# A change to a kernel

A Trainium2 kernel in raw Bass. Each change is traced through the code before it is run; then its result is given, and at the end why.

## The inputs

From the reference program:

~~~python
kernel_name = 'mk_decoder_preln_d2_seqx_r8_ce5e76'
~~~

The reference program's inputs, by name, type and shape:

~~~text
x: float32 [4, 256, 256]
ctx_512: float32 [4, 256, 64]
L0_attn_w_project: float32 [768, 256]
L0_attn_w_out: float32 [256, 256]
L0_xattn_W_k: float32 [64, 64]
L0_xattn_b_k: float32 [64]
L0_xattn_ln_gamma: float32 [256]
L0_xattn_ln_beta: float32 [256]
L0_ffn_w1: float32 [1024, 256]
L0_ffn_w2: float32 [1024, 256]
L0_ffn_w3: float32 [256, 1024]
L1_attn_Wq: float32 [256, 256]
L1_attn_Wk: float32 [256, 64]
L1_attn_Wv: float32 [256, 64]
L1_attn_Wproj: float32 [256, 256]
L1_xattn_Wq: float32 [2048, 256]
L1_xattn_w_kc_q: float32 [16, 128, 192]
L1_xattn_w_kc_kv: float32 [16, 128, 64]
L1_xattn_W_qr: float32 [16, 192, 64]
L1_xattn_W_kr: float32 [16, 64, 64]
L1_xattn_Wo: float32 [256, 2048]
L1_ffn_gate_w: float32 [32, 256]
L1_ffn_gate_bias: float32 [32]
L1_ffn_w1: float32 [32, 256, 128]
L1_ffn_w2: float32 [32, 128, 256]
L1_ffn_w3: float32 [32, 256, 128]
L1_ffn_shared_gate: float32 [256, 256]
L1_ffn_shared_up: float32 [256, 256]
L1_ffn_shared_down: float32 [256, 256]
~~~

## The kernel

This version passes the check below. Parts that the changes do not touch are left out, as marked.

~~~python
from contextlib import ExitStack
import concourse.bass as bass
# ... lines 3 to 8 stand in the diff
AX = mybir.AxisListType
P = 128
D = 256
NB = 4
SEQ = 256
KD = D // P
NT = NB * SEQ // P
NH = 16
HD = D // NH
PAIRS = NH // 2
# ... lines 19 to 22 left out
DC = 64
CQ = 192
HC = CQ // 2
# ... lines 26 to 28 left out
EG = NE // NG
FE = 128
FS = 256
CAP = 2 * (2 * 128 * TOPK // NE)
EC = 8
NC = NE // EC
SLOTS = EC * CAP
KS = SLOTS // P
STAGES = 6
class Steps:
    def __init__(self, eng, sem):
        self.eng, self.sem, self.done, self.shift = eng, sem, 0, 0
    def mark(self, ins):
        ins.then_inc(self.sem, 1)
        self.done += 1
    def wait(self):
        self.eng.wait_ge(self.sem, self.shift + self.done)
    def wait_apart(self, scrap):
        self.wait()
        self.eng.memset(scrap, 0.0)
    def loop(self, i, first, per):
        self.shift, self.done, self.first, self.per = i * per + first, 0, first, per
    def end(self, count, name):
# ... lines 52 to 60 stand in the diff
        def sb(name, shape, dt=F32):
# ... lines 62 to 67 stand in the diff
        ident_h = sb("ident_h", [P, P], BF16)
        causal = sb("causal", [P, P])
        causal_h = sb("causal_h", [P, P], BF16)
        head_rows = sb("head_rows", [P, 8])
        ones = sb("ones", [P, P])
        halfneg = sb("halfneg", [P, 2])
        epsilons = sb("epsilons", [P, 4])
        scrap = sb("scrap", [P, 1])
        stat = sb("stat", [P, 2, 6])
        mv = sb("mv", [P, 2, 2])
        veps = sb("veps", [P, 2])
# ... lines 79 to 92 stand in the diff
        rsum = sb("rsum", [P, 2, NH])
# ... lines 94 to 101 stand in the diff
        k_r = work[:, 4864:5376].rearrange("p (r n) -> p r n", r=2)
        kM = work[:, 5376:6400].rearrange("p (i e n) -> p i e n", i=2, e=2)
        ctxT = sb("ctxT", [DC, NB, SEQ])
        ctxk = sb("ctxk", [P, NT, DC])
        wk = sb("wk", [DC, DC])
        bk_col = sb("bk_col", [DC, 1])
        bk_row = sb("bk_row", [P, DC])
        gamma = sb("gamma", [P, D])
        beta = sb("beta", [P, D])
        ctb = sb("ctb", [DC, SEQ])
        kvT = sb("kvT", [DC, SEQ])
        kvj = sb("kvj", [P, 2, DC])
        outT = sb("outT", [DC, SEQ])
# ... lines 115 to 117 left out
        early = sb("early", [P, 2 * EC * 768])
        wqkv0 = early[:, 0:1536].rearrange("p (k n) -> p k n", k=KD)
        wo0 = early[:, 1536:2048].rearrange("p (k n) -> p k n", k=KD)
        w_ff = early[:, 2048:2048 + 6144]
        s1 = w_ff[:, 0:2048].rearrange("p (k n) -> p k n", k=KD)
# ... lines 123 to 130 stand in the diff
        wabs = sb("wabs", [P, 3])
        wmean = sb("wmean", [P, 3])
        gmax = sb("gmax", [P, 2, 16])
        grcp = sb("grcp", [P, 2, 16])
# ... lines 135 to 143 left out
        wo_x = raw[:, 8192:12288].rearrange("p (h n) -> p h n", h=NH)
        wqr = raw[0:64, 12288:15360].rearrange("p (h n) -> p h n", h=NH)
        wkr = raw[0:64, 15360:16384].rearrange("p (h n) -> p h n", h=NH)
        cosq = sb("cosq", [HC, 2, SEQ])
# ... lines 148 to 161 stand in the diff
        cT = work[:, 6400:6912].rearrange("p (i n) -> p i n", i=2)
        ew = raw[:, 0:12288].rearrange("p (i w n) -> p i w n", i=2, w=3)
        XN = raw[:, 12288:14336].rearrange("p (t n) -> p t n", t=NT)
        bufT = raw[:, 14336:15360].rearrange("p (k n) -> p k n", k=KD)
# ... lines 166 to 170 left out
        sd = sb("sd", [P, KD, D])
        later = sb("later", [P, 128 + 32 + 64 + 16])
        before = later[:, 0:128]
# ... lines 174 to 212 left out
        mv_ready = sem("mv_ready")
        veps_ready = sem("veps_ready")
        rstd_ready = sem("rstd_ready")
        xn_ready = sem("xn_ready")
        xnTp_ready = sem("xnTp_ready")
        xnT_ready = sem("xnT_ready")
        x_done = sem("x_done")
# ... lines 220 to 238 left out
        y_ready = sem("y_ready")
# ... lines 240 to 263 left out
        hT_ready = sem("hT_ready")
        fold_psum = sem("fold_psum")
        fold_act = sem("fold_act")
        fold_dve = sem("fold_dve")
# ... lines 268 to 279 stand in the diff
        pxT_psum = sem("pxT_psum")
        pxT_ready = sem("pxT_ready")
        cx_psum = sem("cx_psum")
        cn_ready = sem("cn_ready")
        cT_psum = sem("cT_psum")
        cT_ready = sem("cT_ready")
# ... lines 286 to 309 left out
        def _(sp):
            def load(dst, src, s):
                sp.dma_start(dst, src).then_inc(s, 16)
# ... lines 313 to 359 left out
            sp.wait_ge(x_done, NB * STAGES + (NC * NT // 2 if STAGES > 5 else 0))
            sp.dma_start(out.rearrange("(t p) d -> p t d", p=P), X[:]).then_inc(s_out, 16)
            sp.wait_ge(s_out, 16)
        @block.gpsimd
        def _(pool):
# ... lines 365 to 369 left out
            def rstd_of(n, eps, mv_s, veps_s, rstd_s):
                pool.wait_ge(mv_s, 2 * (n + 1))
                pool.tensor_tensor(veps[:], mv[:, :, 1], epsilons[:, 0:2] if eps == 1e-5 else epsilons[:, 2:4],
                                   ALU.add).then_inc(veps_s, 1)
                pool.wait_ge(veps_s, n + 1)
                pool.tensor_tensor(rstd[:], veps[:], halfneg[:], ALU.pow).then_inc(rstd_s, 1)
            def norm(n):
                rstd_of(n, 1e-5, mv_ready, veps_ready, rstd_ready)
            def attention(l):
                for u, b, j in slots():
                    v = u + 2
                    if 0 <= v < UNITS:
                        if v % PAIRS == 0:
                            pool.wait_ge(k_ready[l], v // PAIRS + 1)
# ... lines 384 to 386 left out
                        for e in range(2):
                            pool.tensor_tensor(kM[:, v % 2, e, :], kT[:, (v // PAIRS) % 2, g, :],
                                               head_rows[:, 2 * pj + e:2 * pj + e + 1].to_broadcast([P, SEQ]),
                                               ALU.mult).then_inc(kM_ready[l], 1)
                    if j == 5 and b + 2 < NB:
                        norm(b + 2 + 3 * NB * l)
            pool.wait_ge(s_const, 3 * 16)
            attention(0)
            if STAGES > 1:
                pool.wait_ge(s_ctx, 7 * 16)
                with pool.Fori(0, NB) as b:
                    pool.tensor_copy(ctb[:].unsqueeze(1), ctxT[:, bass.ts(b, 1), :]).then_inc(ctb_ready, 1)
                    norm(b + NB)
                    rstd_of(b, 1e-6, smv_ready, sveps_ready, srstd_ready)
            if STAGES > 2:
                with pool.Fori(0, NB) as b:
                    norm(b + 2 * NB)
# ... lines 404 to 418 stand in the diff
                    pool.wait_ge(xn_ready, b * 2 + (10 * NB + 2))
                    pool.tensor_copy(XN[:, bass.ts(b, 2), :], xn[:]).then_inc(xn_kept, 1)
                for c in range(NC):
                    for t in range(NT):
# ... lines 423 to 425 left out
                        pool.tensor_tensor(hotw[:, t].rearrange("p (e n) -> p e n", e=EC),
                                           hot[:, t].rearrange("p (e n) -> p e n", e=EC),
                                           wgt[:, t, c * EC:(c + 1) * EC].unsqueeze(2).to_broadcast([P, EC, CAP]),
                                           ALU.mult).then_inc(hotw_ready, 1)
        @block.scalar
        def _(act):
            act.preload_act_table(ACT.Exp)
            def copy_xnT(n):
                act.wait_ge(xnTp_ready, n + 1)
                act.activation(xnT[:], bank[:, 7, :].rearrange("p (k n) -> p k n", k=KD), ACT.Copy).then_inc(xnT_ready, 1)
            def attention(l):
                def exps(u):
                    i, b, j = u % 2, u // PAIRS, u % PAIRS
                    for r in range(2):
# ... lines 440 to 444 left out
                        for e in range(2):
                            n = SEQ if r else P
                            dst = prob[:, i, e, 1:3, :].rearrange("p k n -> p (k n)") if r else prob[:, i, e, 0, :]
                            act.activation(dst, bank[:, 2 * i + r, e * n:(e + 1) * n], ACT.Exp,
                                           bias=nmax[:, i, 2 * r + e:2 * r + e + 1],
                                           accum_out=asums[:, b % 2, r, 2 * j + e:2 * j + e + 1]).then_inc(p_ready[l], 1)
                shared = bank[:, 7, :].rearrange("p (k n) -> p k n", k=KD)
                for u, b, j in slots():
                    if 0 <= u + 1 < UNITS:
                        exps(u + 1)
                    if 0 <= u < UNITS:
# ... lines 456 to 458 left out
                        act.activation(probT[:, u % 2, 4:6, :], bank[:, 5, 0:256].rearrange("p (m n) -> p m n", m=2),
                                       ACT.Copy).then_inc(pT5_ready[l], 1)
                    n, i = b + 1, (b + 1) % 2
                    if 0 <= n < NB:
# ... lines 463 to 467 left out
                        if j == (4 if l else 2):
                            act.wait_ge(proj[l], (4 * n + 4) if l else (3 * n + 2))
                            act.activation(kT[:, i], shared, ACT.Copy).then_inc(k_ready[l], 1)
                        if l == 0 and j == 3:
                            act.wait_ge(proj[l], 3 * n + 3)
                            act.activation(V[:, i], shared, ACT.Copy).then_inc(v_ready[l], 1)
                    if 0 <= b - 1 < NB and j == 5:
                        act.wait_ge(oT_psum[l], b)
                        act.activation(OT[:], shared, ACT.Copy).then_inc(oT_ready[l], 1)
            attention(0)
            if STAGES > 1:
                with act.Fori(0, NB) as b:
                    copy_xnT(b + NB)
                    act.wait_ge(kv_psum, b + 1)
                    act.activation(kvT[:], bank[0:DC, 0, 0:SEQ], ACT.Identity, bias=bk_col[:, 0:1]).then_inc(kvT_ready, 1)
                    act.wait_ge(outT_psum, b + 1)
                    act.activation(outT[:], bank[0:DC, 2, 0:SEQ], ACT.Copy, scale=float(D) ** -0.5).then_inc(outT_ready, 1)
                    act.wait_ge(smax_ready, b + 1)
                    for r in range(2):
                        act.activation(prob_x[:, r, :], simg[:, r, :], ACT.Exp, bias=nmax[:, 0, r:r + 1],
                                       accum_out=sums[:, r, 0:1]).then_inc(sexp_ready, 1)
            if STAGES > 2:
# ... lines 490 to 494 left out
                act.activation(wmean[:], bank[:, 6, 0:3], ACT.Copy, scale=1.0 / (D * FF)).then_inc(sign_ready, 1)
                act.wait_ge(sign_ready, 4)
                with act.Fori(0, NB) as b:
# ... lines 498 to 503 left out
                    for r in range(2):
                        act.wait_ge(hT_psum, b * 2 + (r + 1))
                        act.activation(hidT[:, r], bank[:, 4:6, :].rearrange("p a (m n) -> p (a m) n", m=4),
                                       ACT.Copy).then_inc(hT_ready, 1)
            if STAGES > 3:
                act.preload_act_table(ACT.Exp)
                attention(1)
            if STAGES > 4:
                for h in range(NH):
                    act.wait_ge(fold_psum, h + 1)
                    act.activation(Aq[:, h], bank[:, h % 2, 0:2 * CQ].rearrange("p (k n) -> p k n", k=KD),
# ... lines 515 to 547 stand in the diff
                    copy_xnT(b + 5 * NB)
                    act.wait_ge(lg_psum, b + 1)
                    act.activation(lg[:, bass.ts(b, 2), :], bank[:, 0, 0:2 * NE].rearrange("p (r e) -> p r e", r=2),
                                   ACT.Copy).then_inc(lg_ready, 1)
                    act.wait_ge(sh_psum, b + 1)
                    act.activation(sh_g, bank[:, 1, :].rearrange("p (f n) -> p f n", f=2), ACT.Silu).then_inc(shg_ready, 1)
                act.preload_act_table(ACT.Exp)
                act.wait_ge(lg_ready, NB)
                act.activation(scb, lg[:], ACT.Exp, scale=-1.0).then_inc(esig_ready, 1)
                act.preload_act_table(ACT.Silu)
                for c in range(NC):
                    act.wait_ge(gat_psum, c + 1)
                    act.activation(bufT, bank[:, 0:2, :], ACT.Copy).then_inc(buf_ready, 1)
                    for t in range(NT):
                        act.wait_ge(hotT_psum, NT * c + t + 1)
                        act.activation(hotT[:, t], bank[:, 2 + t % 2, :].rearrange("p (k n) -> p k n", k=KS),
                                       ACT.Copy).then_inc(hotT_ready, 1)
# ... lines 565 to 567 left out
                    act.activation(ob, bank[:, 6:8, :].rearrange("p a (k n) -> p (a k) n", k=2), ACT.Copy).then_inc(ob_ready, 1)
        @block.vector
        def _(dve):
            dve.wait_ge(s_const, 3 * 16)
            dve.tensor_copy(ident_h[:], ident[:]).then_inc(casts, 1)
            dve.tensor_copy(causal_h[:], causal[:]).then_inc(casts, 1)
            dve.wait_ge(s_x, 16)
            def norm(n, b, st):
                for r in range(2):
                    st.mark(dve.bn_stats(stat[:, r, :], X[:, bass.ts(b, 2), :][:, r, :]))
                st.wait_apart(scrap[:])
                for r in range(2):
                    dve.bn_aggr(mv[:, r, :], stat[:, r, :]).then_inc(mv_ready, 1)
                dve.wait_ge(mv_ready, 2 * n + 2)
                dve.wait_ge(rstd_ready, n + 1)
                for r in range(2):
                    dve.tensor_scalar(xn[:, r, :], X[:, bass.ts(b, 2), :][:, r, :], mv[:, r, 0:1], rstd[:, r:r + 1],
                                      ALU.subtract, ALU.mult).then_inc(xn_ready, 1)
            def add_y(n, b, col, scale=None):
                dve.wait_ge(y_ready, n + 1)
                xb = X[:, bass.ts(b, 2), :]
                y = col.rearrange("p (r n) -> p r n", r=2)
                if scale is None:
                    dve.tensor_tensor(xb, y, xb, ALU.add).then_inc(x_done, 1)
                else:
                    dve.scalar_tensor_tensor(xb, y, scale, xb, ALU.mult, ALU.add).then_inc(x_done, 1)
            def attention(l, st):
# ... lines 595 to 615 left out
                def rope(n, r):
                    dve.wait_ge(proj[1], 4 * n + r + 1)
                    src = bank[:, 7, 0:320].rearrange("p (h n) -> p h n", n=HD)
# ... lines 619 to 663 left out
            if STAGES > 1:
                st = Steps(dve, dve_steps[1])
                with dve.Fori(0, NB) as b:
# ... lines 667 to 692 left out
                    for r in range(2):
                        xb = X[:, bass.ts(b, 2), :][:, r, :]
# ... lines 695 to 700 left out
            if STAGES > 2:
# ... lines 702 to 714 left out
                with dve.Fori(0, NB) as b:
                    st.loop(b, 0, 23)
                    dve.wait_ge(x_done, b + (NB + 1))
                    norm(b + 2 * NB, b, st)
                    dve.wait_ge(xn_ready, b * 2 + (4 * NB + 2))
                    xg = xn[:].rearrange("p r (g n) -> p (r g) n", n=GRP)
                    st.mark(dve.tensor_reduce(gmax[:, 0, 0:8], xg, AX.X, ALU.max, apply_absolute_value=True))
                    st.wait()
                    scales(0, 8)
                    st.mark(dve.tensor_tensor(xg, xg, grcp[:, 0, 0:8].unsqueeze(2).to_broadcast([P, 8, GRP]), ALU.mult))
                    st.wait()
                    st.mark(dve.tensor_scalar(xg, xg, ROUND, -ROUND, ALU.add, ALU.add))
                    st.wait()
                    dve.tensor_tensor(xg, xg, gscl[:, 0, 0:8].unsqueeze(2).to_broadcast([P, 8, GRP]),
                                      ALU.mult).then_inc(xq_ready, 1)
                    def hidden(r):
                        for c in range(2):
                            dve.wait_ge(gate_ready, b * 4 + (2 * r + c + 1))
                            o = slice(c * 512, (c + 1) * 512)
                            dve.scalar_tensor_tensor(hid[:, r, o], bank[:, 2 * c + 1, :], wmean[:, 1:2], gate_f[:, r, o],
                                                     ALU.mult, ALU.mult).then_inc(hid_used, 1)
                    def quant(r):
# ... lines 737 to 739 left out
                        st.wait()
                        scales(r, 16)
                        st.mark(dve.tensor_tensor(hg, hg, grcp[:, r, :].unsqueeze(2).to_broadcast([P, 16, GRP]), ALU.mult))
                        st.wait()
                        st.mark(dve.tensor_scalar(hg, hg, ROUND, -ROUND, ALU.add, ALU.add))
                        st.wait()
                        dve.tensor_tensor(hg, hg, gscl[:, r, :].unsqueeze(2).to_broadcast([P, 16, GRP]),
                                          ALU.mult).then_inc(hq_ready, 1)
# ... lines 748 to 751 left out
                    add_y(b + NB, b, bank[:, 6, :], wmean[:, 2:3])
                st.end(NB, "feed forward 0")
            if STAGES > 3:
                dve.wait_ge(s_w1, 4 * 16)
                dve.wait_ge(x_done, 3 * NB)
                attention(1, Steps(dve, dve_steps[3]))
# ... lines 758 to 808 stand in the diff
                with dve.Fori(0, NB) as b:
                    st.loop(b, 0, 2)
                    dve.wait_ge(x_done, b + (4 * NB + 1))
                    norm(b + 5 * NB, b, st)
                    dve.wait_ge(shg_ready, b + 1)
                    dve.tensor_tensor(sh_h, bank[:, 2, :].rearrange("p (f n) -> p f n", f=2), sh_g, ALU.mult).then_inc(shh_ready, 1)
                    add_y(b + 4 * NB, b, bank[:, 3, :])
                st.end(NB, "shared expert")
                def step(ins):
                    st.mark(ins)
                    st.wait()
# ... lines 820 to 825 left out
                st.wait()
# ... lines 827 to 842 left out
                st.wait()
                for t in range(NT):
                    st.mark(dve.max_index(idx_u[:, t, :], top_e[:, t, :], tmp_e[:, t, :]))
                st.wait()
# ... lines 847 to 850 left out
                st.wait()
# ... lines 852 to 871 left out
                for c in range(NC):
# ... lines 873 to 883 left out
                    for q in range(NT // 2):
                        n = c * (NT // 2) + q
                        dve.wait_ge(ey_psum, n + 1)
                        xb = X[:, 2 * q:2 * q + 2, :]
# ... lines 888 to 891 left out
        def _(pe):
            mm, tr = pe.matmul, pe.transpose
            pe.wait_ge(s_const, 3 * 16)
            pe.wait_ge(casts, 2)
            def turn_xn(n, ready=None, count=None, then=None):
                pe.wait_ge(xn_ready if ready is None else ready, 2 * n + 2 if ready is None else count)
                for k in range(KD):
                    for r in range(2):
                        o = tr(bank[:, 7, k * SEQ + r * P:k * SEQ + (r + 1) * P], xn[:, r, k * P:(k + 1) * P], ident[:])
                o.then_inc(xnTp_ready, 1)
                if then:
                    then()
                pe.wait_ge(xnT_ready, n + 1)
            def attention(l):
# ... lines 906 to 1018 left out
            if STAGES > 1:
                pe.wait_ge(s_ctx, 7 * 16)
                with pe.Fori(0, NB) as b:
                    pe.wait_ge(ctb_ready, b + 1)
                    for r in range(2):
                        mm(bank[:, 1, r * DC:(r + 1) * DC], ctb[:, r * P:(r + 1) * P], wk[:], start=True, stop=True,
                           skip_group_check=True)
# ... lines 1026 to 1033 left out
                    for r in range(2):
                        o = mm(bank[:, 3, r * SEQ:(r + 1) * SEQ], outT[:, r * P:(r + 1) * P], kvT[:], start=True, stop=True,
                               skip_group_check=True)
                    o.then_inc(sim_ready, 1)
            if STAGES > 2:
# ... lines 1039 to 1042 left out
                with pe.Fori(0, NB) as b:
# ... lines 1044 to 1066 left out
                    o.then_inc(y_ready, 1)
# ... lines 1068 to 1070 left out
            if STAGES > 4:
                pe.wait_ge(s_wx, 10 * 16)
                for h in range(NH):
                    if h >= 2:
                        pe.wait_ge(fold_act, h - 1)
# ... lines 1076 to 1079 left out
                for g in range(NH // 4):
                    pe.wait_ge(fold_act, NH + g - 1)
                    for m in range(8):
                        h, f = 4 * g + m // 2, m % 2
                        o = mm(bank[0:HC, g % 2, m * DC:(m + 1) * DC], wqr[:, h, f * HC:(f + 1) * HC], wkr[:, h, :],
                               start=True, stop=True, skip_group_check=True)
                    o.then_inc(fold_psum, 1)
                for g in range(PAIRS // 2):
                    pe.wait_ge(fold_act, NH + NH // 4 + g - 1)
                    for m in range(4):
                        h, j = 4 * g + m, m // 2
                        o = mm(bank[DC * (m % 2):DC * (m % 2 + 1), g % 2, j * D:(j + 1) * D], wckv[:, h, :], wo_x[:, h, :],
# ... lines 1092 to 1171 stand in the diff
                    turn_xn(b + 5 * NB)
                    for r in range(2):
                        for k in range(KD):
                            o = mm(bank[:, 0, r * NE:(r + 1) * NE], xnT[:, k, r * P:(r + 1) * P], gw[:, k, :],
                                   start=(k == 0), stop=(k == KD - 1), skip_group_check=True)
                    o.then_inc(lg_psum, 1)
                    for w, src in enumerate((sg, su)):
                        for f in range(2):
                            for k in range(KD):
                                o = mm(bank[:, 1 + w, f * SEQ:(f + 1) * SEQ], src[:, k, f * P:(f + 1) * P], xnT[:, k, :],
                                       start=(k == 0), stop=(k == KD - 1), skip_group_check=True)
# ... lines 1183 to 1188 left out
                    o.then_inc(y_ready, 1)
# ... lines 1190 to 1193 left out
                for c in range(NC):
                    i = c % 2
                    if c > 0:
                        pe.wait_ge(x_done, 6 * NB + 4 * c)
# ... lines 1198 to 1238 left out
def kernel(x, ctx_512, L0_attn_w_project, L0_attn_w_out, L0_xattn_W_k, L0_xattn_b_k, L0_xattn_ln_gamma, L0_xattn_ln_beta,
# ... lines 1240 to 1254 left out
    sinq = np.concatenate([sq[:, HC:], -sq[:, :HC]], axis=1)
# ... lines 1256 to 1299 left out
~~~

## The check

Each version is built for the chip and then run in the instruction-level simulator with its race detector on. The run must end, and the outputs must be finite and agree with the reference within bounds. A version can fail by a data race, a semaphore race, a deadlock, NaN or inf, wrong values, a read of memory that it has not written, or a refusal by the build. The simulator fills memory that was never written with NaN and refuses most reads of bytes that still belong to an earlier tile.

## Change 1, to the kernel above

~~~diff
--- before.py
+++ after.py
@@ -3,6 +3,7 @@
 from concourse import mybir
 F32 = mybir.dt.float32
 BF16 = mybir.dt.bfloat16
+F32R = mybir.dt.float32r
 U32 = mybir.dt.uint32
 ALU = mybir.AluOpType
 ACT = mybir.ActivationFunctionType
@@ -52,9 +53,13 @@
         assert self.done == self.per, (name, "increments in an iteration:", self.done)
         self.shift, self.done = 0, self.first + count * self.per
 UNITS = NB * PAIRS
+CROSS = NB * NH
 def slots():
     for u in range(-2 * PAIRS, UNITS + PAIRS):
         yield u, u // PAIRS, u % PAIRS
+def cross_slots():
+    for u in range(-1, CROSS + 4):
+        yield u, u // NH, u % NH
 def build(nc, a, out):
     ctx = ExitStack()
     with ctx:
@@ -62,6 +67,10 @@
             return ctx.enter_context(nc.sbuf_tensor(name, shape, dt))
         def sem(name):
             return ctx.enter_context(nc.semaphore(name))
+        room = (nc.sbuf_base + 31) // 32 * 32
+        sb("shared_room", [P, 4096])
+        def at(name, shape, start, dt=F32):
+            return nc.alloc_sbuf_tensor_at(name, shape, dt, offset=room + start)
         bank = ctx.enter_context(nc.psum_tensor("bank", [P, 8, 512], F32))
         X = sb("X", [P, NT, D])
         ident = sb("ident", [P, P])
@@ -79,14 +88,15 @@
         rstd = sb("rstd", [P, 2])
         xns = sb("xns", [P, 2, 2, D])
         xn = xns[:, 0]
-        xnT = sb("xnT", [P, KD, SEQ])
+        xnTs = sb("xnTs", [P, 2, KD, SEQ])
+        xnT = xnTs[:, 0]
         wqkv1 = sb("wqkv1", [P, KD, 384])
         wo1 = sb("wo1", [P, KD, D])
         cos1 = sb("cos1", [P, 2, HD])
         sin1 = sb("sin1", [P, 2, HD])
-        qT = sb("qT", [P, 2, KD, SEQ])
-        kT = sb("kT", [P, 2, KD, SEQ])
-        V = sb("V", [P, 2, 2, D])
+        qT = at("qT", [P, 2, KD, SEQ], 0)
+        kT = at("kT", [P, 2, KD, SEQ], 4096)
+        V = at("V", [P, 2, 2, D], 8192)
         nmax = sb("nmax", [P, 2, 4])
         asums = sb("asums", [P, 2, 2, NH])
         sums = sb("sums", [P, 2, NH])
@@ -94,8 +104,8 @@
         work = sb("work", [P, 14 * 512])
         prob = work[:, 0:1536].rearrange("p (i e k n) -> p i e k n", i=2, e=2, k=3)
         probT = work[:, 1536:3072].rearrange("p (i m n) -> p i m n", i=2, m=6)
-        On = sb("On", [P, 2, D])
-        OT = sb("OT", [P, KD, SEQ])
+        On = at("On", [P, 2, D], 12288)
+        OT = at("OT", [P, KD, SEQ], 14336)
         qk_c = work[:, 3072:3712].rearrange("p (r n) -> p r n", r=2)
         qk_s = work[:, 3712:4352].rearrange("p (r n) -> p r n", r=2)
         q_r = work[:, 4352:4864].rearrange("p (r n) -> p r n", r=2)
@@ -123,8 +133,8 @@
         s2 = w_ff[:, 2048:4096].rearrange("p (k n) -> p k n", k=KD)
         s3 = w_ff[:, 4096:6144].rearrange("p (k n) -> p k n", k=FF // P)
         Aq = early[:, 0:6144].rearrange("p (h k n) -> p h k n", h=NH, k=KD)
-        Gq = early[0:HC, 6144:8192].rearrange("p (h f n) -> p h f n", h=NH, f=2)
-        Cx = early[:, 8192:10240].rearrange("p (j n) -> p j n", j=PAIRS)
+        Gq = early[0:HC, 6144:10240].rearrange("p (m e n) -> p m e n", m=2 * NH, e=2)
+        Cx = early[:, 10240:12288].rearrange("p (j n) -> p j n", j=PAIRS)
         hot = early[:, 0:4096].rearrange("p (t n) -> p t n", t=NT)
         hotw = early[:, 4096:8192].rearrange("p (t n) -> p t n", t=NT)
         hotT = early[:, 8192:12288].rearrange("p (t k n) -> p t k n", t=NT, k=KS)
@@ -148,14 +158,14 @@
         sinq = sb("sinq", [HC, 2, SEQ])
         cosk = sb("cosk", [P, 2, DC])
         sink = sb("sink", [P, 2, DC])
-        kvr = sb("kvr", [P, 2, DC])
-        kvrT = sb("kvrT", [DC, SEQ])
-        kv_c = work[:, 0:128].rearrange("p (r n) -> p r n", r=2)
-        kv_s = work[:, 128:256].rearrange("p (r n) -> p r n", r=2)
+        kvr = at("kvr", [P, NT, 2, DC], 10240)
+        kk = at("kk", [P, NB, 2, SEQ], 0, F32R)
+        zz = at("zz", [P, 2, SEQ], 8192, F32R)
+        kv_c = work[:, 0:512].rearrange("p (b r n) -> p b r n", b=NB, r=2)
+        kv_s = work[:, 512:1024].rearrange("p (b r n) -> p b r n", b=NB, r=2)
         qx_c = work[0:HC, 256:1280].rearrange("p (i f n) -> p i f n", i=2, f=2)
         qx_s = work[0:HC, 1280:2304].rearrange("p (i f n) -> p i f n", i=2, f=2)
         qx_r = work[0:HC, 2304:3328].rearrange("p (i f n) -> p i f n", i=2, f=2)
-        zT = work[0:DC, 3328:3840].rearrange("p (i n) -> p i n", i=2)
         px = work[:, 3840:4864].rearrange("p (i r n) -> p i r n", i=2, r=2)
         pxT = work[:, 4864:5888].rearrange("p (i k n) -> p i k n", i=2, k=2)
         cn = work[:, 5888:6400].rearrange("p (i r n) -> p i r n", i=2, r=2)
@@ -268,12 +278,15 @@
         ctk_ready = sem("ctk_ready")
         kvr_ready = sem("kvr_ready")
         kvrT_psum = sem("kvrT_psum")
-        kvrT_ready = sem("kvrT_ready")
+        kk_lead = sem("kk_lead")
+        kk_ready = sem("kk_ready")
         qx_psum = sem("qx_psum")
         qx_cs = sem("qx_cs")
         qx_ready = sem("qx_ready")
         z_psum = sem("z_psum")
         z_ready = sem("z_ready")
+        z_split = sem("z_split")
+        kv_parts = sem("kv_parts")
         sx_ready = sem("sx_ready")
         mx_ready = sem("mx_ready")
         px_ready = sem("px_ready")
@@ -404,15 +417,18 @@
             if STAGES > 3:
                 attention(1)
             if STAGES > 4:
-                with pool.Fori(0, NB) as b:
-                    norm(b + 4 * NB)
-                    for h in range(NH):
-                        pool.wait_ge(qx_cs, b * (2 * NH) + 2 * (h + 1))
-                        if h >= 2:
-                            pool.wait_ge(z_psum, b * NH + (h - 1))
+                norm(4 * NB)
+                for u, b, h in cross_slots():
+                    v = u + 1
+                    if 0 <= v < CROSS:
+                        pool.wait_ge(qx_cs, 2 * (v + 1))
+                        if v >= 2:
+                            pool.wait_ge(z_psum, v - 1)
                         for f in range(2):
-                            pool.tensor_tensor(qx_r[:, h % 2, f], qx_c[:, h % 2, f], qx_s[:, h % 2, 1 - f],
+                            pool.tensor_tensor(qx_r[:, v % 2, f], qx_c[:, v % 2, f], qx_s[:, v % 2, 1 - f],
                                                ALU.add).then_inc(qx_ready, 1)
+                    if h == 4 and 0 <= b < NB - 1:
+                        norm(4 * NB + b + 1)
             if STAGES > 5:
                 with pool.Fori(0, NB) as b:
                     norm(b + 5 * NB)
@@ -515,33 +531,44 @@
                                    ACT.Copy).then_inc(fold_act, 1)
                 for g in range(NH // 4):
                     act.wait_ge(fold_psum, NH + g + 1)
-                    act.activation(Gq[:, 4 * g:4 * g + 4], bank[0:HC, g % 2, :].rearrange("p (h f n) -> p h f n", h=4, f=2),
-                                   ACT.Copy).then_inc(fold_act, 1)
+                    act.activation(Gq[:, 8 * g:8 * g + 8], bank[0:HC, g % 2, :].rearrange("p (m n) -> p m n", m=8).unsqueeze(
+                        2).to_broadcast([HC, 8, 2, DC]), ACT.Copy).then_inc(fold_act, 1)
                 for g in range(PAIRS // 2):
                     act.wait_ge(fold_psum, NH + NH // 4 + g + 1)
                     act.activation(Cx[:, 2 * g:2 * g + 2], bank[:, g % 2, :].rearrange("p (j n) -> p j n", j=2),
                                    ACT.Copy).then_inc(fold_act, 1)
-                with act.Fori(0, NB) as b:
-                    act.wait_ge(kvrT_psum, b + 1)
-                    act.activation(kvrT[:], bank[0:DC, 6, 0:SEQ], ACT.Copy).then_inc(kvrT_ready, 1)
-                    copy_xnT(b + 4 * NB)
-                    for i in range(1, NH + 4):
-                        h = i - 1
-                        if h < NH:
-                            act.wait_ge(z_psum, b * NH + (h + 1))
-                            act.activation(zT[:, h % 2], bank[0:DC, 2, 0:SEQ], ACT.Copy).then_inc(z_ready, 1)
-                            act.wait_ge(mx_ready, b * NH + (h + 1))
-                            if h >= 2:
-                                act.wait_ge(pxT_psum, b * NH + (h - 1))
-                            for r in range(2):
-                                act.activation(px[:, h % 2, r, :], bank[:, 3 + h % 2, r * SEQ:(r + 1) * SEQ], ACT.Exp,
-                                               bias=nmax[:, h % 2, r:r + 1],
-                                               accum_out=sums[:, r, h:h + 1]).then_inc(px_ready, 1)
-                        h = i - 3
-                        if h >= 0 and h % 2 == 1:
-                            j = h // 2
-                            act.wait_ge(cT_psum, b * PAIRS + (j + 1))
-                            act.activation(cT[:, j % 2], bank[:, 2, 256:512], ACT.Copy).then_inc(cT_ready, 1)
+                act.wait_ge(kvrT_psum, 1)
+                act.activation(kk[:, :, 0, :], bank[:, 5:7, :].rearrange("p a (b n) -> p (a b) n", b=2), ACT.Copy).then_inc(kk_lead, 1)
+                copy_xnT(4 * NB)
+                for u, b, h in cross_slots():
+                    w = u - 4
+                    if w >= 0 and w % 2 == 1:
+                        j = w // 2
+                        act.wait_ge(cT_psum, j + 1)
+                        act.activation(cT[:, j % 2], bank[:, 2, 256:512], ACT.Copy).then_inc(cT_ready, 1)
+                    w = u - 1
+                    if 0 <= w < CROSS:
+                        act.wait_ge(mx_ready, w + 1)
+                        if w >= 2:
+                            act.wait_ge(pxT_psum, w - 1)
+                        for r in range(2):
+                            act.activation(px[:, w % 2, r, :], bank[:, 3 + w % 2, r * SEQ:(r + 1) * SEQ], ACT.Exp,
+                                           bias=nmax[:, w % 2, r:r + 1],
+                                           accum_out=sums[:, r, w % NH:w % NH + 1]).then_inc(px_ready, 1)
+                    if 0 <= u < CROSS:
+                        act.wait_ge(z_psum, u + 1)
+                        if u >= 2:
+                            act.wait_ge(sx_ready, u - 1)
+                        act.activation(zz[:, u % 2], bank[:, 2, 0:SEQ], ACT.Copy).then_inc(z_ready, 1)
+                    if 0 <= w < CROSS:
+                        act.wait_ge(pxT_psum, w + 1)
+                        if w >= 2:
+                            act.wait_ge(cx_psum, w - 1)
+                        act.activation(pxT[:, w % 2], bank[:, 5, :].rearrange("p (k n) -> p k n", k=2), ACT.Copy).then_inc(pxT_ready, 1)
+                    if h == 8 and 0 <= b < NB - 1:
+                        act.wait_ge(xnTp_ready, 4 * NB + b + 2)
+                        act.activation(xnTs[:, (b + 1) % 2], bank[:, u % 2, :].rearrange("p (k n) -> p k n", k=KD),
+                                       ACT.Copy).then_inc(xnT_ready, 1)
             if STAGES > 5:
                 act.preload_act_table(ACT.Silu)
                 with act.Fori(0, NB) as b:
@@ -758,51 +785,73 @@
             if STAGES > 4:
                 dve.wait_ge(s_wx, 10 * 16)
                 st = Steps(dve, dve_steps[4])
-                with dve.Fori(0, NB) as b:
-                    st.loop(b, 0, 2 + 3 + NH)
-                    src = ctxk[:, bass.ts(b, 2), :]
-                    st.mark(dve.tensor_tensor(kv_c, src, cosk[:], ALU.mult))
-                    for f in range(2):
-                        o = DC // 2 * f
-                        st.mark(dve.tensor_tensor(kv_s[:, :, o:o + 32], src[:, :, 32 - o:64 - o], sink[:, :, o:o + 32], ALU.mult))
+                src = ctxk[:].rearrange("p (b r) n -> p b r n", b=NB)
+                dve.tensor_tensor(kv_c, src, cosk[:].unsqueeze(1).to_broadcast([P, NB, 2, DC]), ALU.mult).then_inc(kv_parts, 1)
+                for f in range(2):
+                    o = DC // 2 * f
+                    dve.tensor_tensor(kv_s[:, :, :, o:o + 32], src[:, :, :, 32 - o:64 - o],
+                                      sink[:, :, o:o + 32].unsqueeze(1).to_broadcast([P, NB, 2, 32]), ALU.mult).then_inc(kv_parts, 1)
+                dve.wait_ge(kv_parts, 3)
+                for e in range(2):
+                    dve.tensor_tensor(kvr[:, :, e, :], kv_c.rearrange("p b r n -> p (b r) n"),
+                                      kv_s.rearrange("p b r n -> p (b r) n"), ALU.add).then_inc(kvr_ready, 1)
+                def cross_stats(b):
+                    for r in range(2):
+                        st.mark(dve.bn_stats(stat[:, r, :], X[:, 2 * b + r, :]))
                     st.wait()
-                    dve.tensor_tensor(kvr[:], kv_c, kv_s, ALU.add).then_inc(kvr_ready, 1)
-                    dve.wait_ge(x_done, b + (3 * NB + 1))
-                    norm(b + 4 * NB, b, st)
-                    for i in range(NH + 2):
-                        if i < NH:
-                            h = i
-                            dve.wait_ge(qx_psum, b * NH + (h + 1))
-                            if h >= 2:
-                                dve.wait_ge(qx_ready, b * (2 * NH) + 2 * (h - 1))
-                            q = bank[0:HC, h % 2, :].rearrange("p (f n) -> p f n", f=2)
-                            dve.tensor_tensor(qx_c[:, h % 2], q, cosq[:], ALU.mult).then_inc(qx_cs, 1)
-                            dve.tensor_tensor(qx_s[:, h % 2], q, sinq[:], ALU.mult).then_inc(qx_cs, 1)
-                        if i >= 2:
-                            h = i - 2
-                            dve.wait_ge(pxT_psum, b * NH + (h + 1))
-                            if h >= 2:
-                                dve.wait_ge(cx_psum, b * NH + (h - 1))
-                            dve.tensor_copy(pxT[:, h % 2], bank[:, 5, :].rearrange("p (k n) -> p k n", k=2)).then_inc(pxT_ready, 1)
-                        if 1 <= i <= NH:
-                            h = i - 1
-                            dve.wait_ge(sx_ready, b * NH + (h + 1))
-                            dve.tensor_reduce(nmax[:, h % 2, 0:2], bank[:, 3 + h % 2, :].rearrange("p (r n) -> p r n", r=2),
-                                              AX.X, ALU.max, negate=True).then_inc(mx_ready, 1)
-                        if i >= 2:
-                            h = i - 2
-                            j, e = h // 2, h % 2
-                            dve.wait_ge(px_ready, b * (2 * NH) + 2 * (h + 1))
-                            st.mark(dve.reciprocal(rsum[:, :, h], sums[:, :, h]))
-                            dve.wait_ge(cx_psum, b * NH + (h + 1))
-                            if e == 0 and j >= 2:
-                                dve.wait_ge(cT_psum, b * PAIRS + (j - 1))
-                            st.wait()
-                            dve.tensor_tensor(cn[:, j % 2, :, e * DC:(e + 1) * DC],
-                                              bank[:, 6, 0:256].rearrange("p (r n) -> p r n", r=2)[:, :, e * DC:(e + 1) * DC],
-                                              rsum[:, :, h:h + 1].to_broadcast([P, 2, DC]), ALU.mult).then_inc(cn_ready, 1)
-                    add_y(b + 3 * NB, b, bank[:, 7, :])
-                st.end(NB, "cross attention 1")
+                    for r in range(2):
+                        dve.bn_aggr(mv[:, r, :], stat[:, r, :]).then_inc(mv_ready, 1)
+                def cross_apply(b):
+                    dve.wait_ge(mv_ready, 2 * (4 * NB + b) + 2)
+                    dve.wait_ge(rstd_ready, 4 * NB + b + 1)
+                    for r in range(2):
+                        dve.tensor_scalar(xns[:, b % 2, r, :], X[:, 2 * b + r, :], mv[:, r, 0:1], rstd[:, r:r + 1],
+                                          ALU.subtract, ALU.mult).then_inc(xn_ready, 1)
+                dve.wait_ge(x_done, 4 * NB)
+                cross_stats(0)
+                cross_apply(0)
+                dve.wait_ge(kk_lead, 1)
+                dve.tensor_tensor(kk[:, :, 1, :], bank[:, 5:7, :].rearrange("p a (b n) -> p (a b) n", b=2),
+                                  kk[:, :, 0, :].bitcast(F32), ALU.subtract).then_inc(kk_ready, 1)
+                for u, b, h in cross_slots():
+                    w = u - 1
+                    if 0 <= w < CROSS:
+                        dve.wait_ge(sx_ready, w + 1)
+                        dve.tensor_reduce(nmax[:, w % 2, 0:2], bank[:, 3 + w % 2, :].rearrange("p (r n) -> p r n", r=2),
+                                          AX.X, ALU.max, negate=True).then_inc(mx_ready, 1)
+                    w = u + 1
+                    if w < CROSS:
+                        dve.wait_ge(qx_psum, w + 1)
+                        if w >= 2:
+                            dve.wait_ge(qx_ready, 2 * (w - 1))
+                        q = bank[0:HC, w % 2, :].rearrange("p (f n) -> p f n", f=2)
+                        dve.tensor_tensor(qx_c[:, w % 2], q, cosq[:], ALU.mult).then_inc(qx_cs, 1)
+                        dve.tensor_tensor(qx_s[:, w % 2], q, sinq[:], ALU.mult).then_inc(qx_cs, 1)
+                    if 0 <= u < CROSS:
+                        dve.wait_ge(z_ready, u + 1)
+                        dve.tensor_tensor(zz[DC:P, u % 2], bank[DC:P, 2, 0:SEQ], zz[DC:P, u % 2].bitcast(F32),
+                                          ALU.subtract).then_inc(z_split, 1)
+                    w = u - 2
+                    if 0 <= w < CROSS:
+                        j, e, k = w // 2, w % 2, w % NH
+                        dve.wait_ge(px_ready, 2 * (w + 1))
+                        st.mark(dve.reciprocal(rsum[:, :, k], sums[:, :, k]))
+                        dve.wait_ge(cx_psum, w + 1)
+                        if e == 0 and j >= 2:
+                            dve.wait_ge(cT_psum, j - 1)
+                        st.wait()
+                        dve.tensor_tensor(cn[:, j % 2, :, e * DC:(e + 1) * DC],
+                                          bank[:, 6, 0:256].rearrange("p (r n) -> p r n", r=2)[:, :, e * DC:(e + 1) * DC],
+                                          rsum[:, :, k:k + 1].to_broadcast([P, 2, DC]), ALU.mult).then_inc(cn_ready, 1)
+                    if 0 <= b < NB - 1:
+                        if h == 4:
+                            cross_stats(b + 1)
+                        if h == 6:
+                            cross_apply(b + 1)
+                    if b >= 1 and h == 3:
+                        dve.wait_ge(y_ready, 3 * NB + b)
+                        xb = X[:, 2 * b - 2:2 * b, :]
+                        dve.tensor_tensor(xb, bank[:, 7, :].rearrange("p (r n) -> p r n", r=2), xb, ALU.add).then_inc(x_done, 1)
             if STAGES > 5:
                 dve.wait_ge(s_wm, 6 * 16)
                 st = Steps(dve, dve_steps[5])
@@ -1092,80 +1141,95 @@
                                start=True, stop=True, skip_group_check=True)
                     o.then_inc(fold_psum, 1)
                 pe.wait_ge(fold_act, NH + NH // 4 + PAIRS // 2)
-                with pe.Fori(0, NB) as b:
-                    pe.wait_ge(kvr_ready, b + 1)
-                    def turn_kvr():
+                pe.wait_ge(kvr_ready, 2)
+                for t in range(NT):
+                    o = tr(bank[:, 5 + t // 4, (t % 4) * P:(t % 4 + 1) * P], kvr[:, t].rearrange("p e n -> p (e n)"), ident[:])
+                o.then_inc(kvrT_psum, 1)
+                turn_xn(4 * NB)
+                for u, b, h in cross_slots():
+                    v = u + 1
+                    if v < CROSS:
+                        bv, hv = v // NH, v % NH
+                        if v >= 2:
+                            pe.wait_ge(qx_cs, 2 * (v - 1))
+                        if hv == 10 and bv < NB - 1:
+                            pe.wait_ge(xnT_ready, 4 * NB + bv + 2)
+                        for f in range(2):
+                            for k in range(KD):
+                                o = mm(bank[0:HC, v % 2, f * SEQ:(f + 1) * SEQ], Aq[:, hv, k, f * HC:(f + 1) * HC],
+                                       xnTs[:, bv % 2, k, :], start=(k == 0), stop=(k == KD - 1), skip_group_check=True)
+                        o.then_inc(qx_psum, 1)
+                    if 0 <= u < CROSS:
+                        pe.wait_ge(qx_ready, 2 * (u + 1))
+                        if u >= 1:
+                            pe.wait_ge(z_split, u)
+                        if u >= 5:
+                            pe.wait_ge(cT_ready, (u - 3) // 2)
+                        for f in range(2):
+                            o = mm(bank[:, 2, 0:SEQ], Gq[:, 2 * h + f].rearrange("p e n -> p (e n)"), qx_r[:, u % 2, f, :],
+                                   start=(f == 0), stop=(f == 1), skip_group_check=True)
+                        o.then_inc(z_psum, 1)
+                    w = u - 1
+                    if 0 <= w < CROSS:
+                        pe.wait_ge(px_ready, 2 * (w + 1))
+                        if w >= 1:
+                            pe.wait_ge(pxT_ready, w)
+                        if w == 0:
+                            pe.wait_ge(kk_ready, 1)
+                        for k in range(2):
+                            for r in range(2):
+                                o = tr(bank[:, 5, k * SEQ + r * P:k * SEQ + (r + 1) * P],
+                                       px[:, w % 2, r, k * P:(k + 1) * P], ident[:])
+                        o.then_inc(pxT_psum, 1)
+                    w = u - 2
+                    if 0 <= w < CROSS:
+                        e = w % 2
+                        pe.wait_ge(pxT_ready, w + 1)
+                        if w >= 1:
+                            pe.wait_ge(cn_ready, w)
                         for r in range(2):
-                            o = tr(bank[0:DC, 6, r * P:(r + 1) * P], kvr[:, r, :], ident[:])
-                        o.then_inc(kvrT_psum, 1)
-                    turn_xn(b + 4 * NB, then=turn_kvr)
-                    pe.wait_ge(kvrT_ready, b + 1)
-                    for i in range(NH + 4):
-                        if i < NH:
-                            h = i
-                            if h >= 2:
-                                pe.wait_ge(qx_cs, b * (2 * NH) + 2 * (h - 1))
-                            for f in range(2):
-                                for k in range(KD):
-                                    o = mm(bank[0:HC, h % 2, f * SEQ:(f + 1) * SEQ], Aq[:, h, k, f * HC:(f + 1) * HC],
-                                           xnT[:, k, :], start=(k == 0), stop=(k == KD - 1), skip_group_check=True)
-                            o.then_inc(qx_psum, 1)
-                        if 1 <= i <= NH:
-                            h = i - 1
-                            pe.wait_ge(qx_ready, b * (2 * NH) + 2 * (h + 1))
-                            if h >= 1:
-                                pe.wait_ge(z_ready, b * NH + h)
-                            if h >= 4:
-                                pe.wait_ge(cT_ready, b * PAIRS + (h - 2) // 2)
-                            for f in range(2):
-                                o = mm(bank[0:DC, 2, 0:SEQ], Gq[:, h, f, :], qx_r[:, h % 2, f, :], start=(f == 0), stop=(f == 1))
-                            o.then_inc(z_psum, 1)
-                        if 2 <= i < NH + 2:
-                            h = i - 2
-                            pe.wait_ge(px_ready, b * (2 * NH) + 2 * (h + 1))
-                            if h >= 1:
-                                pe.wait_ge(pxT_ready, b * NH + h)
                             for k in range(2):
-                                for r in range(2):
-                                    o = tr(bank[:, 5, k * SEQ + r * P:k * SEQ + (r + 1) * P],
-                                           px[:, h % 2, r, k * P:(k + 1) * P], ident[:])
-                            o.then_inc(pxT_psum, 1)
-                        if 1 <= i <= NH:
-                            h = i - 1
-                            pe.wait_ge(z_ready, b * NH + (h + 1))
+                                o = mm(bank[:, 6, r * P + e * DC:r * P + (e + 1) * DC], pxT[:, w % 2, k, r * P:(r + 1) * P],
+                                       kvr[:, 2 * (w // NH) + k, 0, :], start=(k == 0), stop=(k == 1), skip_group_check=True)
+                        o.then_inc(cx_psum, 1)
+                    w = u - 4
+                    if w >= 0 and w % 2 == 1:
+                        j = w // 2
+                        pe.wait_ge(cT_ready, j + 1)
+                        if j % PAIRS == 0 and j:
+                            pe.wait_ge(x_done, 4 * NB + j // PAIRS)
+                        for r in range(2):
+                            o = mm(bank[:, 7, r * D:(r + 1) * D], cT[:, j % 2, r * P:(r + 1) * P], Cx[:, j % PAIRS, :],
+                                   start=(j % PAIRS == 0 and r == 0), stop=(j % PAIRS == PAIRS - 1), skip_group_check=True)
+                        if j % PAIRS == PAIRS - 1:
+                            o.then_inc(y_ready, 1)
+                    if 0 <= u < CROSS:
+                        if u == 0:
+                            pe.wait_ge(kk_ready, 1)
+                        pe.wait_ge(z_split, u + 1)
+                        if u >= 2:
+                            pe.wait_ge(px_ready, 2 * (u - 1))
+                        for r in range(2):
+                            for part in range(2):
+                                o = mm(bank[:, 3 + u % 2, r * SEQ:(r + 1) * SEQ], zz[:, u % 2, r * P:(r + 1) * P],
+                                       kk[:, b, part, :], start=(part == 0), stop=(part == 1), skip_group_check=True)
+                        o.then_inc(sx_ready, 1)
+                    w = u - 3
+                    if 0 <= w < CROSS and w % 2 == 1:
+                        j = w // 2
+                        pe.wait_ge(cn_ready, w + 1)
+                        pe.wait_ge(z_split, min(u + 1, CROSS))
+                        for r in range(2):
+                            o = tr(bank[:, 2, 256 + r * P:256 + (r + 1) * P], cn[:, j % 2, r, :], ident[:])
+                        o.then_inc(cT_psum, 1)
+                    if h == 8 and 0 <= b < NB - 1:
+                        pe.wait_ge(xn_ready, 2 * (4 * NB + b + 1) + 2)
+                        pe.wait_ge(qx_cs, 2 * (u + 1))
+                        for k in range(KD):
                             for r in range(2):
-                                o = mm(bank[:, 3 + h % 2, r * SEQ:(r + 1) * SEQ], zT[:, h % 2, r * P:(r + 1) * P], kvrT[:],
-                                       start=True, stop=True, skip_group_check=True)
-                            o.then_inc(sx_ready, 1)
-                        if 2 <= i < NH + 2:
-                            h = i - 2
-                            e = h % 2
-                            pe.wait_ge(pxT_ready, b * NH + (h + 1))
-                            if h >= 1:
-                                pe.wait_ge(cn_ready, b * NH + h)
-                            for r in range(2):
-                                for k in range(2):
-                                    o = mm(bank[:, 6, r * P + e * DC:r * P + (e + 1) * DC], pxT[:, h % 2, k, r * P:(r + 1) * P],
-                                           kvr[:, k, :], start=(k == 0), stop=(k == 1), skip_group_check=True)
-                            o.then_inc(cx_psum, 1)
-                        h = i - 3
-                        if h >= 0 and h % 2 == 1:
-                            j = h // 2
-                            pe.wait_ge(cn_ready, b * NH + (h + 1))
-                            if j >= 1:
-                                pe.wait_ge(cT_ready, b * PAIRS + j)
-                            for r in range(2):
-                                o = tr(bank[:, 2, 256 + r * P:256 + (r + 1) * P], cn[:, j % 2, r, :], ident[:])
-                            o.then_inc(cT_psum, 1)
-                        h = i - 4
-                        if h >= 0 and h % 2 == 1 or i == NH + 3:
-                            jj = [h // 2] if h % 2 == 1 else []
-                            for j in jj:
-                                pe.wait_ge(cT_ready, b * PAIRS + (j + 1))
-                                for r in range(2):
-                                    o = mm(bank[:, 7, r * D:(r + 1) * D], cT[:, j % 2, r * P:(r + 1) * P], Cx[:, j, :],
-                                           start=(j == 0 and r == 0), stop=(j == PAIRS - 1), skip_group_check=True)
-                    o.then_inc(y_ready, 1)
+                                o = tr(bank[:, u % 2, k * SEQ + r * P:k * SEQ + (r + 1) * P],
+                                       xns[:, (b + 1) % 2, r, k * P:(k + 1) * P], ident[:])
+                        o.then_inc(xnTp_ready, 1)
             if STAGES > 5:
                 pe.wait_ge(s_wm, 6 * 16)
                 with pe.Fori(0, NB) as b:
~~~

### Trace

1. The hunks, in order.
- `F32R`, `CROSS` = 64 and `cross_slots()` (u from -1 to 67) are new.
- `shared_room` is 16384 B per partition; `at()` places qT, kT, V, On, OT in it, and later kvr, kk, zz.
- `xnT` becomes half of `xnTs`. Gq doubles to early 6144:10240, and Cx moves to 10240:12288.
- kv_c and kv_s take work 0:1024. kvrT and zT go.
- Semaphores kk_lead, kk_ready, z_split and kv_parts arrive; kvrT_ready leaves.
- Pool, ACT, DVE and PE stage-4 loops become one unrolled 64-head pipeline over banks 0 to 7. Scores use float32r lead and residual parts, and pxT copies move from DVE to ACT.

2. Room bytes. qT is 2*2*256*4 = 4096 at 0, kT 4096 to 8192, V to 12288, On 2048 to 14336, OT 2048 to 16384, which equals 4096 fp32. Second life: kk is 4*2*256*4 = 8192 at 0, zz 2048 to 10240, kvr 8*2*64*4 = 4096 to 14336. These three are disjoint. Space grows by 2048 for xnTs, less 512 and 1024 for the removed tensors, so the sum is skipped.

3. Does kvr overwrite V[1] and On while PE still reads them? DVE writes kvr after `attention(1, ...)`, whose body is left out. `add_y` waits on `y_ready`, and DVE then requires `x_done` 4*NB. If the last add closes attention, the last projection has finished, and the Trainium skill says matmuls complete in program order. kk comes later still, behind `kvrT_psum`. No fault shows in the printed lines.

4. kv_c/kv_s against qx_c (work 256:1280, rows 0:96) now overlap. DVE writes qx_c only after `qx_psum` 1, and PE reaches that after `pe.wait_ge(kvr_ready, 2)`, so the reads of kv_c and kv_s are complete. The three products are guarded by `kv_parts` 3. Shapes [P,4,2,64] and [P,4,2,32] fit three free dims.

5. Layouts. `kvr[:, t]` flattens to 128 columns (e n); its transpose puts k on partitions 0:64 and again on 64:128. t = 0..3 fill bank 5 as batches 0 and 1, t = 4..7 fill bank 6. The view `p a (b n) -> p (a b) n` is [128,4,256], matching `kk[:, :, 0, :]`. DVE takes the residual after `kk_lead`.
Gq: fold column m = 2*(h-4g)+f, so slot 8g+m = 2h+f, which z reads. The two copies of n give z on 128 partitions. early ends at 12288, as does Cx. Whether early 10240:12288 has another user at this time lies partly in omitted lines; none is printed before hotT in stage 5.

6. Arithmetic. zz holds the lead on 0:64 and `bank - zz` on 64:128. Part 0 gives zl*kl + zr*kl, part 1 gives zl*kr + zr*kr; the sum is the full product. Both matmul operands are F32R, written as F32R by ACT or DVE. The subtract has one PSUM and one SBUF input, both starting at 64, so it is within the one-PSUM-input rule of VectorE in the Trainium skill.

7. Bank 2 (z in 0:256, cT in 256:512). z of u waits `z_split` u and, from u=5, `cT_ready` (u-3)//2. Transposes for j come at u=2j+4: j=0 at u=4, and z of u=5 needs cT_ready 1. u=6 needs 1; u=7 needs 2, with j=1 transposed at u=6. These transposes wait `z_split` min(u+1,64), so DVE has left the bank. Could ACT's cT read meet DVE's z read? ACT copies cT j at the start of slot 2j+5; DVE's z_split of that slot waits for `z_ready`, issued later on ACT. The earlier z_split precedes the transposes. Ordered.

8. Banks 3 and 4: scores u wait `px_ready` 2(u-1), the exps of u-2; ACT's exps wait for `mx_ready`. Bank 5: transposes w wait `pxT_ready` w, and w=0 also waits `kk_ready`, covering the kvr transposes there. Bank 6: cx waits `cn_ready` w, after kk_ready in PE order. The start flag clears bits of the whole bank, but each k pair is adjacent, so no open group is cut.

9. Bank 7. `turn_xn(4 * NB)` finishes by its xnT_ready wait. Projection of j=8 is at u=21 and waits `x_done` 17; DVE adds batch 0 at u=19 after `y_ready` 13 (three earlier stages give 12). The last batch: j=31 at w=63, u=67, and DVE has b=4, h=3 at u=67, adding X[:,6:8]. The start on r=0 clears the bank and r=1 then overwrites.

10. Next batch's norm, b=0: DVE stats at u=4, pool `norm(17)` at u=4 after v=5, apply at u=6 into xns[:,1]. PE at u=8 waits `xn_ready` 36 and `qx_cs` 18, so bank 0 has been read, and transposes into it. ACT copies to xnTs[:,1] at `xnTp_ready` 18. PE's next write of bank 0 is v=10, where hv == 10 waits `xnT_ready` 18. Heads 10 to 15 still read xnTs[:,0]; v=16 reads half 1.

11. Ring buffers. px[w%2] waits `pxT_psum` w-1; pxT waits `cx_psum` w-1; qx_r waits `z_psum` v-1; qx_c waits `qx_ready` 2(w-1); zz waits `sx_ready` u-1; cn waits `cT_psum` j-1. Each names the reader two back. cT[j%2] is rewritten after the transposes of j, which PE issues (u=2j+4) after the projection of j-2 (u=2j+1).

12. Is there a cycle in slot u? PE qx u+1 needs DVE of slot u-2; z u needs pool's v=u from slot u-1. ACT exps u-1 need DVE max u-1, which needs scores of PE slot u-1. PE transposes u-1 need those exps, which precede ACT's wait on z. DVE's z_split needs ACT zz, then PE scores u proceed after cx u-2, whose waits are from slot u-1. DVE's cn waits for cx of PE slot u, which precedes the scores. At u=-1 only qx 0 runs; in the tail, z and scores stop and cT, cx and projection drain. No cycle appears.

13. Dropping `wait_apart`'s memset: `cross_stats` still marks both bn_stats and calls `st.wait()` before bn_aggr, so data is complete by semaphore. That `st.wait()` also covers the reads of mv in the earlier `cross_apply` before bn_aggr rewrites mv, and Pool waits for `mv_ready`, which DVE raises after those reads, before it rewrites rstd. Removing `st.end` and `loop` leaves shift 0 and done counting straight; stage 5 makes a new Steps. Final x_done is 5*NB, as stage 5's `b + (4 * NB + 1)` expects.

14. Weighing: no certain fault was met. Residual risks are the float32r operand rules of the builder, the fixed-address allocation, and early 10240:12288. The riskiest access is bank 2 shared by three engines, closed by `pe.wait_ge(z_split, min(u + 1, CROSS))`. The forecast is a pass.

Verdict before the run: it passes the check (chance of passing: 80 in 100).

### Result

The version passed the check.

## Why change 1 passed

A near version was refused by the build:

~~~text
AssertionError: ran out of SBUF while allocating tensor kk (dt.float32r[128, 4, 2, 256]); need 8192B, have 6464B (base=222880, top=229344)
  line 1357, in kernel: build(nc, aps, out)
  line 158, in build: kk = sb("kk", [P, NB, 2, SEQ], F32R)
  line 67, in sb: return ctx.enter_context(nc.sbuf_tensor(name, shape, dt))
~~~

From that version to this one:

~~~diff
--- before.py
+++ after.py
@@ -36,5 +36,5 @@
 SLOTS = EC * CAP
 KS = SLOTS // P
-STAGES = 5
+STAGES = 6
 class Steps:
     def __init__(self, eng, sem):
@@ -68,4 +68,8 @@
         def sem(name):
             return ctx.enter_context(nc.semaphore(name))
+        room = (nc.sbuf_base + 31) // 32 * 32
+        sb("shared_room", [P, 4096])
+        def at(name, shape, start, dt=F32):
+            return nc.alloc_sbuf_tensor_at(name, shape, dt, offset=room + start)
         bank = ctx.enter_context(nc.psum_tensor("bank", [P, 8, 512], F32))
         X = sb("X", [P, NT, D])
@@ -91,7 +95,7 @@
         cos1 = sb("cos1", [P, 2, HD])
         sin1 = sb("sin1", [P, 2, HD])
-        qT = sb("qT", [P, 2, KD, SEQ])
-        kT = sb("kT", [P, 2, KD, SEQ])
-        V = sb("V", [P, 2, 2, D])
+        qT = at("qT", [P, 2, KD, SEQ], 0)
+        kT = at("kT", [P, 2, KD, SEQ], 4096)
+        V = at("V", [P, 2, 2, D], 8192)
         nmax = sb("nmax", [P, 2, 4])
         asums = sb("asums", [P, 2, 2, NH])
@@ -101,6 +105,6 @@
         prob = work[:, 0:1536].rearrange("p (i e k n) -> p i e k n", i=2, e=2, k=3)
         probT = work[:, 1536:3072].rearrange("p (i m n) -> p i m n", i=2, m=6)
-        On = sb("On", [P, 2, D])
-        OT = sb("OT", [P, KD, SEQ])
+        On = at("On", [P, 2, D], 12288)
+        OT = at("OT", [P, KD, SEQ], 14336)
         qk_c = work[:, 3072:3712].rearrange("p (r n) -> p r n", r=2)
         qk_s = work[:, 3712:4352].rearrange("p (r n) -> p r n", r=2)
@@ -155,7 +159,7 @@
         cosk = sb("cosk", [P, 2, DC])
         sink = sb("sink", [P, 2, DC])
-        kvr = sb("kvr", [P, NT, 2, DC])
-        kk = sb("kk", [P, NB, 2, SEQ], F32R)
-        zz = sb("zz", [P, 2, SEQ], F32R)
+        kvr = at("kvr", [P, NT, 2, DC], 10240)
+        kk = at("kk", [P, NB, 2, SEQ], 0, F32R)
+        zz = at("zz", [P, 2, SEQ], 8192, F32R)
         kv_c = work[:, 0:512].rearrange("p (b r n) -> p b r n", b=NB, r=2)
         kv_s = work[:, 512:1024].rearrange("p (b r n) -> p b r n", b=NB, r=2)
~~~

The easiest place to break is the reuse of one 16384-byte room. qT, kT and V take 4096 bytes each, On and OT 2048 each. In stage 4 kk lies at 0 to 8192 over qT and kT, zz at 8192 to 10240 over V[0], and kvr at 10240 to 14336 over V[1] and On.

The near version gave kvr, kk and zz their own space. Its message gives the rule: kk needs 8192 B and 229344 - 222880 = 6464 remain, 1728 short, with zz's 2048 still to come. `kk = at("kk", [P, NB, 2, SEQ], 0, F32R)` and its two neighbours take 14336 bytes off that demand.

Reuse is sound only if the attention tensors are dead. For kk, `act.wait_ge(kvrT_psum, 1)` waits on transposes that PE issues after its attention matmuls, and the PSUM page of the Trainium skill says matmuls complete in program order. zz waits for `z_psum`, later still. Pool also reads kT, to write `kM`; the PE waits that would close those reads are in left-out lines.

For kvr, DVE writes after `attention(1, Steps(dve, dve_steps[3]))`. The waits that finish the reads of V[1] and On are in left-out lines; the race detector's pass shows them ordered in the simulator. A run on the chip: not run.

The trace in hindsight. The forecast was right. Steps 2 and 3 took up the central risk, the disjoint places and the dead tensors under them, though step 3 did not settle it; steps 7 to 12 closed the pipeline.

Step 3 leans on "DVE then requires `x_done` 4*NB". In the code both kvr writes come before `dve.wait_ge(x_done, 4 * NB)`, so that wait cannot protect V[1] or On; only DVE's place after `attention(1, ...)` and its left-out waits can. The pass settles this, in the simulator.

Step 2 skipped the space sum. Net growth is 2048 - 512 - 1024 = 512 bytes, and the build accepted it. Step 5 rested on left-out lines for early 10240:12288. The doubts of step 14 over float32r operands and fixed-address allocation are settled for the build.

To carry over. When tensors are moved to fixed addresses over older ones to save SBUF, add up the ranges in bytes and find, for each new first write, a wait or an explicit drain placed before it that follows the last read and the last write of the tensor beneath.
